# A change to a kernel

A Trainium2 kernel in raw Bass. Each change is traced through the code before it is run; then its result is given, and at the end why.

## The inputs

The reference program's inputs, by name, type and shape:

~~~text
L0_attn_x: float32 [1, 2048, 128]
L0_attn_wq: float32 [128, 128]
L0_attn_wk: float32 [128, 128]
L0_attn_wv: float32 [128, 128]
L0_attn_wo: float32 [128, 128]
L0_attn_w1: float32 [128, 352]
L0_attn_w2: float32 [352, 128]
L0_attn_w3: float32 [128, 352]
L0_attn_ln1_g: float32 [128]
L0_attn_ln1_b: float32 [128]
L0_attn_ln2_g: float32 [128]
L0_attn_ln2_b: float32 [128]
L0_ffn_gate_W: float32 [128, 8]
L0_ffn_mlp_W1: float32 [4, 128, 512]
L0_ffn_mlp_b1: float32 [4, 512]
L0_ffn_mlp_W2: float32 [4, 512, 128]
L0_ffn_mlp_b2: float32 [4, 128]
L0_ffn_kan_ln_g0: float32 [4, 128]
L0_ffn_kan_ln_b0: float32 [4, 128]
L0_ffn_kan_sl_W0: float32 [4, 1024, 256]
L0_ffn_kan_sl_b0: float32 [4, 256]
L0_ffn_kan_ln_g1: float32 [4, 256]
L0_ffn_kan_ln_b1: float32 [4, 256]
L0_ffn_kan_sl_W1: float32 [4, 2048, 128]
L0_ffn_kan_sl_b1: float32 [4, 128]
~~~

## The kernel

This version passes the check below. Parts that the changes do not touch are left out, as marked.

~~~python
from contextlib import ExitStack
import numpy as np
import concourse.bass as bass
from concourse import mybir
ALU = mybir.AluOpType
ACT = mybir.ActivationFunctionType
AX = mybir.AxisListType
F32 = mybir.dt.float32
BF16 = mybir.dt.bfloat16
F16 = mybir.dt.float16
I32 = mybir.dt.int32
U32 = mybir.dt.uint32
P = 128
T = 2048
NT = T // P
C = 128
NE = 8
# ... lines 18 to 41 left out
    sb, sem = k.sb, k.sem
# ... lines 43 to 78 left out
    sb = k.sb
# ... lines 80 to 96 left out
def moe_weights(nc, k, ctx, n):
    sb = lambda name, shape: ctx.enter_context(nc.sbuf_tensor(f"{name}_{n}", shape, F32))
# ... lines 99 to 119 left out
    q.dma_start(k.kan_w1[:, e], a.kan_sl_W1[e].rearrange("(c p g) o -> p c g o", p=P, g=G)
                ).then_inc(k.kan_loaded[n][e], 16)
N_MLP = E2 + 3
EARLY = 1
FOLDS = (G.bit_length() - 1) + ((F2C * G).bit_length() - 1)
def route(nc, k, a, n):
# ... lines 126 to 132 stand in the diff
        st = sb("st", [P, NT, 6])
        mv = sb("mv", [P, NT, 2])
        var_eps = sb("var_eps", [P, NT])
        var_eps2 = sb("var_eps2", [P, NT])
        rstd = sb("rstd", [P, NT])
        rstd2 = sb("rstd2", [P, NT])
# ... lines 139 to 142 left out
        prob = sb("prob", [P, NT, NE])
# ... lines 144 to 158 left out
        at = sb("at", [P, TOPK, NT])
# ... lines 160 to 192 left out
        with nc.Block() as block:
            @block.vector
            def _(dve):
# ... lines 196 to 213 left out
                for t in range(NT):
                    last = nc.vector.tensor_scalar(xn[:, t], k.xs[:, t], mv[:, t, 0:1], rstd[:, t:t + 1],
                                                   ALU.subtract, ALU.mult)
# ... lines 217 to 223 left out
                nc.vector.tensor_tensor(below[:], logit[:], bc(top[:], 2, NE),
                                        ALU.subtract).then_inc(below_ready, 1)
# ... lines 226 to 249 left out
                link(nc.vector.tensor_tensor(base[:], blocks_up_to[:], blocks[:], ALU.subtract))
# ... lines 251 to 253 left out
                link(nc.vector.tensor_tensor(up_to[:], up_to[:], tile_sum[:], ALU.subtract))
# ... lines 255 to 302 left out
                link(nc.vector.tensor_tensor(weighed[:], prob[:], chosen[:], ALU.mult))
                nc.vector.tensor_tensor(tmp[:], pick[:], bc(prob[:], 1, TOPK), ALU.mult)
# ... lines 305 to 318 left out
            def _(sp):
                if n == 0:
                    sp.dma_start(k.xs[:], a.x[0].rearrange("(t p) c -> p t c", p=P)).then_inc(k.x_loaded, 16)
                    load_shared(sp, k, a)
                load_mlps(sp, k, a, n)
                load_kan(sp, k, a, n, 0)
                rows = k.x_rows.rearrange("(h t p) c -> h p t c", h=2, p=P)
                sp.wait_ge(xn_ready, NT)
                sp.dma_start(rows[0], xn[:]).then_inc(k.rows_in_dram[n], 16)
                load_kan(sp, k, a, n, 1)
                sp.wait_ge(xh_ready, NT)
                sp.dma_start(rows[1], xh[:]).then_inc(k.rows_in_dram[n], 16)
                load_kan(sp, k, a, n, 2)
                load_kan(sp, k, a, n, 3)
                sp.wait_ge(k.rows_in_dram[n], 32)
            @block.gpsimd
            def _(pool):
                if n == 0:
                    make_constants(pool, k)
                    pool.wait_ge(k.const_made, k.N_CONST)
                pool.wait_ge(var_ready, 1)
                nc.gpsimd.tensor_tensor(rstd[:], var_eps[:], k.minus_half[:], ALU.pow).then_inc(rstd_ready, 1)
                pool.wait_ge(var_ready, 2)
                nc.gpsimd.tensor_tensor(rstd2[:], var_eps2[:], k.minus_half[:], ALU.pow).then_inc(rstd_ready, 1)
                if n == 0:
                    pool.wait_ge(k.kan_loaded[0][E2 - 1], 16 * 2)
                    by_rows = k.kan_w1[:, E2 - 1].rearrange("p c g o -> p (c g) o")
                    done = 0
                    for src, dst, rows in ((k.kan_w0[:, E2 - 1], fold0, G), (by_rows, fold1, F2C * G)):
                        while rows > 1:
                            rows //= 2
                            nc.gpsimd.tensor_tensor(dst[:, 0:rows], src[:, 0:rows], src[:, rows:2 * rows],
                                                    ALU.add).then_inc(folded, 1)
                            done += 1
                            pool.wait_ge(folded, done)
                            src = dst
                    assert done == FOLDS
# ... lines 356 to 407 left out
            def _(act):
                for g in range(NT // 4):
                    act.wait_ge(xT_ready, g + 1)
                    nc.scalar.copy(xnT[:, g * 4 * P:(g + 1) * 4 * P], xT_ps[g % 2][:]).then_inc(xT_copied, 1)
                act.wait_ge(rstd_ready, 2)
                for t in range(NT):
                    nc.scalar.activation(xh[:, t], xn[:, t], ACT.Copy, scale=rstd2[:, t:t + 1]).then_inc(xh_ready, 1)
                act.wait_ge(below_ready, 1)
                nc.scalar.activation(prob[:], below[:], ACT.Exp).then_inc(prob_ready, 1)
def load_experts(nc, eng, row):
    return nc.values_load_multi_w_load_instructions(
        row, engines=[eng.engine], min_val=0, max_val=E2 - 1,
        skip_runtime_bounds_check_because="the table counts the experts that end before a block, E2 - 1 at most")[1]
def mlp_blocks(nc, k, a, n):
# ... lines 422 to 428 stand in the diff
        hT = sb("m_hT", [P, FC, P])
        y = [sb(f"m_y{u}", [P, C]) for u in range(2)]
        rows_now = [sb(f"m_rows_now{u}", [P, 2], I32) for u in range(2)]
        xT_ps = ps("m_xT_ps", [P, P])
        z_ps = ps("m_z_ps", [P, F])
        zT_ps = ps("m_zT_ps", [P, FC, P])
        y_ps = ps("m_y_ps", [P, C])
        loaded, stored = ([sem(f"m_{x}{u}") for u in range(2)] for x in ("loaded", "stored"))
        turned, xT_ready = sem("m_turned"), sem("m_xT_ready")
        z_done, z_ready, zT_done = sem("m_z_done"), sem("m_z_ready"), sem("m_zT_done")
        hT_ready, y_done, y_ready, y_free = sem("m_hT_ready"), sem("m_y_done"), sem("m_y_ready"), sem("m_y_free")
        cleared, noted, rows_ready = sem("m_cleared"), sem("m_noted"), sem("m_rows_ready")
        def pairs(eng):
            return eng.value_load(k.n_pairs[0:1, 0:1], min_val=1, max_val=(MAXB + 2) // 2)
        def experts(eng, ii):
            return load_experts(nc, eng, k.experts[0:1, 0, bass.ds(ii, 1)])
        with nc.Block() as block:
            @block.gpsimd
            def _(pool):
                end = pairs(pool)
                def gather(u, rows):
                    pool.indirect_dma_start(
                        x_in[u][:], None, k.x_rows,
                        bass.IndirectOffsetOnAxis(ap=rows.bitcast(U32), axis=0)).then_inc(loaded[u], 16)
                def one_round(i, ii, u, first):
                    pool.wait_ge(turned, i + 2)
                    if not first:
                        pool.wait_ge(stored[u], ii * 16)
# ... lines 457 to 464 left out
                    pool.indirect_dma_start(
                        k.y_rows, bass.IndirectOffsetOnAxis(ap=rows_now[u][:, 1:2].bitcast(U32), axis=0),
                        y[u][:], None).then_inc(stored[u], 16)
# ... lines 468 to 476 left out
                for u in range(2):
                    pool.wait_ge(loaded[u], end * 16 + (32 - 16 * u))
                    pool.wait_ge(stored[u], end * 16)
                    pool.sem_inc(noted, 1)
            @block.tensor
            def _(pe):
                end = pairs(pe)
                def turn(u, nth):
                    pe.wait_ge(loaded[u], nth * 16)
# ... lines 486 to 513 left out
            def _(dve):
                end = pairs(dve)
                nc.vector.memset(hT[:], 0.0).then_inc(cleared, 1)
                dve.wait_ge(turned, 1)
                nc.vector.tensor_copy(xT[:], xT_ps[:]).then_inc(xT_ready, 1)
                with dve.Fori(0, end) as ii:
                    e_pair = experts(dve, ii)
                    for u in range(2):
                        i = 2 * ii + u
                        e_last, e = e_pair[u], e_pair[u + 1]
                        dve.wait_ge(z_done, i + 1)
                        nc.vector.tensor_tensor(z[:], z_ps[:], k.mlp_b1[:, bass.ds(e, 1)],
                                                ALU.add).then_inc(z_ready, 1)
                        dve.wait_ge(turned, i + 2)
                        nc.vector.tensor_copy(xT[:], xT_ps[:]).then_inc(xT_ready, 1)
                        dve.wait_ge(y_done, i + 1)
                        dve.wait_ge(y_free, i + 1)
                        nc.vector.tensor_tensor(y[u][:], y_ps[:], k.mlp_b2[:, bass.ds(e_last, 1)],
                                                ALU.add).then_inc(y_ready, 1)
            @block.scalar
            def _(act):
                end = pairs(act)
                act.wait_ge(cleared, 1)
                act.preload_act_table(ACT.Gelu)
                act.sem_inc(hT_ready, 1)
                with act.Fori(0, end) as ii:
                    for u in range(2):
                        act.wait_ge(zT_done, 2 * ii + u + 1)
                        nc.scalar.activation(hT[:], zT_ps[:], ACT.Gelu).then_inc(hT_ready, 1)
def kan_blocks(nc, k, a, n):
# ... lines 544 to 550 stand in the diff
        basis0 = sb("k_basis0", [P, G, P])
        z = sb("k_z", [P, F2])
        st = sb("k_st", [P, 6])
        mv = sb("k_mv", [P, 2])
        var_eps = sb("k_var_eps", [P, 1])
        rstd = sb("k_rstd", [P, 1])
        zn = sb("k_zn", [P, F2])
        h1T = sb("k_h1T", [P, F2C, P])
        tanh1 = sb("k_tanh1", [P, G, F2C, P])
        basis1 = sb("k_basis1", [P, G, F2C, P])
        y = [sb(f"k_y{u}", [P, C]) for u in range(2)]
        rows_now = [sb(f"k_rows_now{u}", [P, 2], I32) for u in range(2)]
        rows_first = sb("k_rows_first", [P, LEAD - 1, 2], I32)
        xT_ps = ps("k_xT_ps", [P, P])
        z_ps = ps("k_z_ps", [P, F2])
        znT_ps = ps("k_znT_ps", [P, F2C, P])
        y_ps = ps("k_y_ps", [P, C])
        loaded, stored = ([sem(f"k_{x}{u}") for u in range(2)] for x in ("loaded", "stored"))
        turned, h0_ready = sem("k_turned"), sem("k_h0_ready")
        tanh0_done, basis0_ready = sem("k_tanh0_done"), sem("k_basis0_ready")
        tanh1_done, basis1_ready = sem("k_tanh1_done"), sem("k_basis1_ready")
        z_done, z_ready, stats_done, var_ready = sem("k_z_done"), sem("k_z_ready"), sem("k_stats_done"), sem("k_var_ready")
        mean_ready, rstd_ready, zn_ready = sem("k_mean_ready"), sem("k_rstd_ready"), sem("k_zn_ready")
        znT_done, h1_ready = sem("k_znT_done"), sem("k_h1_ready")
        y_done, y_ready, y_free = sem("k_y_done"), sem("k_y_ready"), sem("k_y_free")
        noted, rows_ready = sem("k_noted"), sem("k_rows_ready")
        H0, H1 = 2, 4
        G0, G1 = G // H0, G // H1
# ... lines 579 to 582 left out
        with nc.Block() as block:
            @block.gpsimd
            def _(pool):
# ... lines 586 to 590 left out
                def gather(u, rows):
                    pool.indirect_dma_start(
                        x_in[u][:], None, k.x_rows,
                        bass.IndirectOffsetOnAxis(ap=rows.bitcast(U32), axis=0)).then_inc(loaded[u], 16)
                def one_round(i, ii, u, first):
                    pool.wait_ge(turned, i + 2)
                    if not first:
                        pool.wait_ge(stored[u], ii * 16)
# ... lines 599 to 609 left out
                    pool.indirect_dma_start(
                        k.y_rows, bass.IndirectOffsetOnAxis(ap=rows_now[u][:, 1:2].bitcast(U32), axis=0),
                        y[u][:], None).then_inc(stored[u], 16)
# ... lines 613 to 623 left out
                for u in range(2):
                    pool.wait_ge(loaded[u], end * 16 + (32 - 16 * u))
                    pool.wait_ge(stored[u], end * 16)
                    pool.sem_inc(noted, 1)
            @block.tensor
            def _(pe):
                end = pairs(pe)
                def turn(u, nth):
                    pe.wait_ge(loaded[u], nth * 16)
# ... lines 633 to 669 left out
            def _(dve):
# ... lines 671 to 684 left out
                with dve.Fori(0, end) as ii:
                    e_pair = experts(dve, ii)
                    for u in range(2):
# ... lines 688 to 691 left out
                        for h in range(H1):
                            if h == H1 - 1:
                                dve.wait_ge(z_done, i + 1)
                                nc.vector.tensor_tensor(z[:], k.kan_b0[:, bass.ds(e, 1)], z_ps[:],
                                                        ALU.subtract).then_inc(z_ready, 1)
# ... lines 697 to 709 left out
                        nc.vector.tensor_scalar(zn[:], z[:], mv[:, 0:1], rstd[:], ALU.subtract,
# ... lines 711 to 720 left out
                        nc.vector.tensor_tensor(y[u][:], k.kan_b1[:, bass.ds(e_last, 1)], y_ps[:],
                                                ALU.subtract).then_inc(y_ready, 1)
# ... lines 723 to 740 left out
                            if g % G1 == G1 - 1:
                                ins.then_inc(tanh1_done, 1)
                        act.wait_ge(h0_ready, i + 2)
                        act.wait_ge(basis0_ready, H0 * i + H0)
                        tanh0_parts()
def combine(nc, k, a, n, out):
# ... lines 747 to 754 stand in the diff
            @block.scalar
            def _(act):
                for g, part in enumerate(parts):
                    act.dma_start(got[:, 1, part], rows[:, 1, part]).then_inc(loaded[g], 16)
            @block.vector
            def _(dve):
                for g in range(NT // PART):
                    dve.wait_ge(loaded[g], 16 * TOPK)
                    for j in range(TOPK):
                        for t in range(g * PART, (g + 1) * PART):
                            last = nc.vector.scalar_tensor_tensor(k.xs[:, t], got[:, j, t], k.weight[:, j, t:t + 1],
                                                                  k.xs[:, t], ALU.mult, ALU.add)
                        if j == 0:
                            last.then_inc(first_added, 1)
                            dve.wait_ge(first_added, g + 1)
                    last.then_inc(x_ready, 1)
            @block.sync
            def _(sp):
                for g, part in enumerate(parts):
                    sp.dma_start(got[:, 0, part], rows[:, 0, part]).then_inc(loaded[g], 16)
                if out is not None:
                    tiles = out[0].rearrange("(t p) c -> p t c", p=P)
                    for g, part in enumerate(parts):
                        sp.wait_ge(x_ready, g + 1)
                        sp.dma_start(tiles[:, part], k.xs[:, part]).then_inc(k.stored_out, 16)
                    sp.wait_ge(k.stored_out, 16 * (NT // PART))
def moe(nc, k, a, n, out=None):
    with ExitStack() as ctx:
        moe_weights(nc, k, ctx, n)
        route(nc, k, a, n)
        mlp_blocks(nc, k, a, n)
        kan_blocks(nc, k, a, n)
        combine(nc, k, a, n, out)
NH = 16
# ... lines 789 to 804 left out
    link(last)
    for t in range(NT):
        last = dve.bn_aggr(mv[:, t], st[:, t])
    link(last)
    dve.tensor_scalar(var_eps[:], mv[:, :, 1], EPS, None, ALU.add).then_inc(ready, 1)
def project(nc, k, a, s):
# ... lines 811 to 817 stand in the diff
        n1T = sb("n1T", [P, T])
        w = sb("w", [P, 3, C])
        wp = sb("wp", [P, 4, C])
        cos = sb("cos", [P, T])
        sin = sb("sin", [P, T])
        st = sb("st", [P, NT, 6])
        mv = sb("mv", [P, NT, 2])
        rstd_sq = sb("rstd_sq", [P, NT])
        scale = sb("scale", [P, NT])
        var_eps = sb("var_eps", [P, NT])
        rstd = sb("rstd", [P, 2, NT])
        part = sb("part", [P, 2, PARTS, 2 * W4], BF16)
        by_cos = sb("by_cos", [P, W4])
        by_sin = sb("by_sin", [P, W4])
        turned_ = sb("turned", [P, W4])
        rest = sb("rest", [P, W4])
        vrest = sb("vrest", [P, W4])
        vrest2 = sb("vrest2", [P, W4])
        nT_ps = ps("nT_ps", [P, W4])
        q_ps = [[ps(f"q_ps{x}{y}", [P, W4]) for y in range(2)] for x in range(2)]
        v_ps = ps("v_ps", [P, 4, C])
        loaded, w_swapped, var_ready, rstd_ready = sem("loaded"), sem("w_swapped"), sem("var_ready"), sem("rstd_ready")
        n1_ready, nT_done, nT_ready = sem("n1_ready"), sem("nT_done"), sem("nT_ready")
        qk_done, qk_used, v_done, v_used = sem("qk_done"), sem("qk_used"), sem("v_done"), sem("v_used")
        rot_ready, hi_ready, rest_ready, mid_ready = sem("rot_ready"), sem("hi_ready"), sem("rest_ready"), sem("mid_ready")
        parts_ready, k_cleared, q_cleared = sem("parts_ready"), sem("k_cleared"), sem("q_cleared")
        parts_out = [sem(f"parts_out{x}") for x in range(2)]
        v_set, k_ones = sem("v_set"), sem("k_ones")
        stacked = [sem("stacked"), k.sem("stacked_by_pool")]
        v_hi, v_rest, v_mid, v_rest2, v_split = sem("v_hi"), sem("v_rest"), sem("v_mid"), sem("v_rest2"), sem("v_split")
        step = sem("step")
        parts_dram = nc.dram_tensor("qk_parts", [2, 2, PARTS, HD * PAIRS, T], BF16, kind="Internal").ap()
        NU = 2 * NCH
        def key_rows(r0, r1, odd):
            return s.k_stack[r0:r1].bitcast(F32).rearrange("r (p two) t -> r two p t", two=2)[:, odd]
        def half(g):
            return slice((g % 2) * W4, (g % 2 + 1) * W4)
        def load_stack(q, odd, h, x, loaded_by_q):
            cols = slice(2 * h * W4, 2 * (h + 1) * W4)
# ... lines 857 to 868 left out
        with nc.Block() as block:
            @block.sync
            def _(sp):
                sp.dma_start(w[:, 0], a.wq).then_inc(loaded, 16)
                sp.dma_start(w[:, 1], a.wk).then_inc(loaded, 16)
                sp.dma_start(w[:, 2], a.wv).then_inc(loaded, 16)
                sp.dma_start(k.ln_vec[:], a.attn_ln).then_inc(loaded, 16)
                sp.dma_start(cos[:], a.cos).then_inc(loaded, 16)
                sp.dma_start(sin[:], a.sin).then_inc(loaded, 16)
# ... lines 878 to 882 left out
                def store_parts(h, x):
                    cols = slice(2 * h * W4, 2 * (h + 1) * W4)
# ... lines 885 to 929 left out
            def _(dve):
# ... lines 931 to 935 left out
                nc.vector.tensor_copy(s.ident16[:], k.ident[:]).then_inc(s.ident16_ready, 1)
# ... lines 937 to 941 left out
                for t in range(NT):
                    nc.vector.tensor_scalar(s.res[:, t], k.xs[:, t], mv[:, t, 0:1], rstd[:, 0, t:t + 1],
                                            ALU.subtract, ALU.mult)
                dve.wait_ge(rstd_ready, 2)
                link(nc.vector.tensor_tensor(scale[:], rstd[:, 0], rstd[:, 1], ALU.mult))
                for t in range(NT):
                    nc.vector.tensor_scalar(n1[:, t], k.xs[:, t], mv[:, t, 0:1], scale[:, t:t + 1],
                                            ALU.subtract, ALU.mult).then_inc(n1_ready, 1)
                dve.wait_ge(loaded, 16 * 6)
# ... lines 951 to 959 left out
                def values(g):
                    dst = s.v_parts[:, g * 4 + 1:(g + 1) * 4 + 1]
                    by_head = lambda x: x.rearrange("p (t h d) -> p t h d", t=4, h=NH)
                    dve.wait_ge(v_done, g + 1)
                    v = v_ps[:].rearrange("p t (h d) -> p t h d", h=NH)
                    link(nc.vector.tensor_copy(dst[:, :, :, 0:HD], v))
                    nc.vector.tensor_tensor(by_head(vrest[:]), v, dst[:, :, :, 0:HD], ALU.subtract).then_inc(v_used, 1)
                    dve.wait_ge(v_used, g + 1)
                    link(nc.vector.tensor_copy(dst[:, :, :, HD:2 * HD], by_head(vrest[:])))
                    link(nc.vector.tensor_tensor(dst[:, :, :, 2 * HD:3 * HD], by_head(vrest[:]),
                                                 dst[:, :, :, HD:2 * HD], ALU.subtract))
                def last_part(u):
                    x, g = 1 - u % 2, u // 2
                    dve.wait_ge(mid_ready, u + 1)
                    nc.vector.tensor_tensor(part[:, x, 2, half(g)], rest[:], part[:, x, 1, half(g)],
                                            ALU.subtract).then_inc(parts_ready, 1)
                for u in range(NU):
                    x, g = 1 - u % 2, u // 2
                    cols = slice(g * W4, (g + 1) * W4)
# ... lines 979 to 985 left out
                    if u % 2 == 0:
                        values(g)
# ... lines 988 to 991 left out
                    nc.vector.tensor_tensor(rest[:], turned_[:], part[:, x, 0, half(g)],
                                            ALU.subtract).then_inc(rest_ready, 1)
                last_part(NU - 1)
            @block.scalar
            def _(act):
                def chunk_T(g):
                    act.wait_ge(nT_done, g + 1)
                    nc.scalar.activation(n1T[:, g * W4:(g + 1) * W4], nT_ps[:], ACT.Identity,
# ... lines 1000 to 1006 left out
                act.wait_ge(loaded, 16 * 6)
# ... lines 1008 to 1019 left out
            def _(pe):
# ... lines 1021 to 1029 left out
                for u in range(NU):
# ... lines 1031 to 1039 left out
                                                    start=True, stop=True)
                        last.then_inc(v_done, 1)
                    if u >= 2:
                        pe.wait_ge(qk_used, u - 1)
                    nc.tensor.matmul(q_ps[x][0][:], wp[:, x], n1T[:, g * W4:(g + 1) * W4], start=True, stop=True)
                    nc.tensor.matmul(q_ps[x][1][:], wp[:, 2 + x], n1T[:, g * W4:(g + 1) * W4], start=True,
                                     stop=True).then_inc(qk_done, 1)
# ... lines 1047 to 1053 stand in the diff
        mpart = sb("mpart", [NH, PARTS, T], BF16)
        NG = NH // QK_G
        scored, reduced = sem("scored"), sem("reduced")
        mT_done, mT_ready = sem("mT_done"), sem("mT_ready")
        hi, rest1, mid, low, out_done, in_done = (sem("hi"), sem("rest1"), sem("mid"), sem("low"), sem("out_done"),
                                                 sem("in_done"))
        m_dram = nc.dram_tensor("m_parts", [PARTS, NH, T], BF16, kind="Internal").ap()
        with ExitStack() as psctx:
            sc_ps = [psctx.enter_context(nc.psum_tensor(f"x_sc_ps{g}", [P, QK_G, 2 * P], F32)) for g in range(NG)]
            with nc.Block() as block:
                @block.tensor
                def _(pe):
                    pe.wait_ge(s.mask_set, 3)
                    pe.wait_ge(s.ident16_ready, 1)
                    def scores(i, first):
                        keys = P if first else 2 * P
                        for g in range(NG):
                            if not first:
                                pe.wait_ge(reduced, i * NG + g - NG + 1)
                            for b in range(QK_G // 2):
                                h = g * QK_G + 2 * b
                                bank = sc_ps[g][:, 2 * b:2 * b + 2, 2 * P - keys:]
                                nc.tensor.matmul(bank, s.ident16[:], s.mask[:, :, 2 * P - keys:],
                                                 start=True, stop=False)
                                for j in range(2):
                                    q = s.q_stack[:, h // 2, bass.ds(i * P, P)]
                                    kk = s.k_stack[:, h + j, bass.ds(i * P - (keys - P), keys)]
                                    last = nc.tensor.matmul(bank[:, j], q, kk, start=False, stop=(j == 1))
                            last.then_inc(scored, 1)
                    scores(0, True)
                    with pe.Fori(1, NT) as i:
                        scores(i, False)
                @block.vector
                def _(dve):
                    def reduce(i, first):
                        for g in range(NG):
                            dve.wait_ge(scored, i * NG + g + 1)
                            src = sc_ps[g][:, :, P:] if first else sc_ps[g][:]
                            dst = minus_max[:, bass.ds(i, 1), g * QK_G:(g + 1) * QK_G]
                            nc.vector.tensor_reduce(dst, src, AX.X, ALU.max, negate=True).then_inc(reduced, 1)
# ... lines 1094 to 1099 stand in the diff
            def _(pe):
                for t in range(NT):
                    last = nc.tensor.transpose(mT_ps[t // 4][:, (t % 4) * P:(t % 4 + 1) * P], minus_max[:, t],
                                               k.ident[:])
                    if t % 4 == 3:
                        last.then_inc(mT_done, 1)
            @block.vector
            def _(dve):
                for g in range(NT // 4):
                    dve.wait_ge(mT_done, g + 1)
                    last = nc.vector.tensor_copy(mT[:, g * 4 * P:(g + 1) * 4 * P], mT_ps[g][:])
                last.then_inc(mT_ready, 1)
                dve.wait_ge(mT_ready, 1)
                nc.vector.tensor_copy(mpart[:, 0], mT[:]).then_inc(hi, 1)
                dve.wait_ge(hi, 1)
                nc.vector.tensor_tensor(mrest[:], mT[:], mpart[:, 0], ALU.subtract).then_inc(rest1, 1)
                dve.wait_ge(rest1, 1)
                nc.vector.tensor_copy(mpart[:, 1], mrest[:]).then_inc(mid, 1)
                dve.wait_ge(mid, 1)
                nc.vector.tensor_tensor(mpart[:, 2], mrest[:], mpart[:, 1], ALU.subtract).then_inc(low, 1)
            @block.sync
            def _(sp):
                sp.wait_ge(low, 1)
                sp.dma_start(m_dram.rearrange("r h t -> h r t"), mpart[:]).then_inc(out_done, 16)
                sp.wait_ge(out_done, 16)
                for odd in range(2):
                    row = 64 * odd + M_ROW
                    sp.dma_start(s.q_stack[row:row + PARTS, :, 0:T],
                                 m_dram.rearrange("r (p two) t -> two r p t", two=2)[odd]).then_inc(in_done, 16)
                sp.wait_ge(in_done, 32)
def attend(nc, k, a, s):
# ... lines 1131 to 1137 stand in the diff
        prob = [prob_bufs[0], prob_bufs[1], prob_bufs[2], prob_bufs[1]]
        hi = [sb(f"hi{u}", [P, NH, 2 * P], F16) for u in range(2)]
        low = [sb(f"low{u}", [P, NH, 2 * P], F16) for u in range(2)]
        total = sb("total", [P, NH, HD])
        inv = sb("inv", [P, NH])
        sc_ps = [ps(f"sc_ps{g}", [P, QK_G, 2 * P]) for g in range(2)]
        o_ps = [ps(f"o_ps{u}", [P, NH, VW]) for u in range(2)]
        scored, exp_done, out_done = sem("scored"), sem("exp_done"), sem("out_done")
        hi_act, hi_dve = sem("hi_act"), sem("hi_dve")
        low_pool, low_dve = sem("low_pool"), sem("low_dve")
        total_ready, inv_ready, att_ready = sem("total_ready"), sem("inv_ready"), sem("att_ready")
        cleared = sem("cleared")
        def head_slice(g):
            return slice(g * QK_G, (g + 1) * QK_G)
        def all_rounds(eng, one_round):
            for j in range(2):
                one_round(j, j, first=(j == 0), second=(j == 1))
            with eng.Fori(1, NT // 2) as jj:
                for u in range(2):
                    one_round(2 * jj + u, u, first=False, second=False)
        with nc.Block() as block:
# ... lines 1159 to 1168 stand in the diff
                        for m, (p_, tile) in enumerate(terms):
                            last = nc.tensor.matmul(o_ps[u][:, h], p_, s.v_parts[:, bass.ds(tile, 1), h],
                                                    start=(m == 0), stop=(m == 3))
                    last.then_inc(out_done, 1)
                def one_round(j, u, first, second):
                    for g in range(NG):
                        if g >= 2 or not first:
# ... lines 1176 to 1185 left out
                        if not first:
                            if g == 0 and not second:
                                pe.wait_ge(att_ready, j - 1)
                            values(j - 1, 1 - u, g)
                pe.wait_ge(cleared, 2)
                pe.sem_inc(att_ready, 1)
                all_rounds(pe, one_round)
                pe.wait_ge(att_ready, NT - 1)
                for g in range(NG):
                    values(NT - 1, 1, g)
            @block.scalar
            def _(act):
# ... lines 1198 to 1208 stand in the diff
                    if not first:
                        act.wait_ge(out_done, j * NG + g - 3)
                    nc.scalar.copy(hi[u][:, head_slice(g)], prob[g][:]).then_inc(hi_act, 1)
                def one_round(j, u, first, second):
                    exp(j, 0, first)
# ... lines 1214 to 1229 stand in the diff
                def round_off(j, u, g, first):
                    dve.wait_ge(exp_done, j * NG + g + 1)
                    if not first:
# ... lines 1233 to 1242 stand in the diff
                    dve.wait_ge(out_done, j * NG + NG)
                    sums = o_ps[u][:, :, 0:PARTS * HD].rearrange("p h (r d) -> p h d r", r=PARTS)
                    nc.vector.tensor_reduce(total[:], sums, AX.X, ALU.add).then_inc(total_ready, 1)
                    nc.vector.reciprocal(inv[:], o_ps[u][:, :, PARTS * HD]).then_inc(inv_ready, 1)
                    dve.wait_ge(total_ready, j + 1)
                    dve.wait_ge(inv_ready, j + 1)
                    nc.vector.tensor_tensor(
                        s.att[:, bass.ds(j, 1)].rearrange("p t (h d) -> p (t h) d", h=NH), total[:],
                        bc(inv[:], 2, HD), ALU.mult).then_inc(att_ready, 1)
# ... lines 1252 to 1260 stand in the diff
                nc.vector.memset(low[1][:].bitcast(F32), 0.0).then_inc(cleared, 1)
                all_rounds(dve, one_round)
                normalize(NT - 2, 0)
                dve.wait_ge(att_ready, NT)
                normalize(NT - 1, 1)
def finish_attention(nc, k, a, s):
# ... lines 1267 to 1273 stand in the diff
        st = sb("st", [P, NT, 6])
        mv = sb("mv", [P, NT, 2])
        var_eps = sb("var_eps", [P, NT])
        rstd = sb("rstd", [P, NT])
        n2 = [sb(f"n2{u}", [P, 4, C]) for u in range(2)]
        n2T = [sb(f"n2T{u}", [P, W4]) for u in range(2)]
        gate = sb("gate", [P, 3, W4])
        hid = [sb(f"hid{u}", [P, 3, W4]) for u in range(2)]
        T_ps = [ps(f"T_ps{u}", [P, W4]) for u in range(2)]
        w_ps = [ps(f"w_ps{u}", [P, 4, C]) for u in range(2)]
        u1_ps = [ps(f"u1_ps{x}", [P, W4]) for x in range(2)]
        u3_ps = [ps(f"u3_ps{x}", [P, W4]) for x in range(2)]
# ... lines 1286 to 1290 left out
        y_done, h_added, x_ready = sem("y_done"), sem("h_added"), sem("x_ready")
        def chunk(g):
            return slice(4 * g, 4 * g + 4)
        with nc.Block() as block:
            @block.tensor
            def _(pe):
# ... lines 1297 to 1330 left out
                def by_w2(g):
# ... lines 1332 to 1334 left out
                    else:
                        pe.wait_ge(x_ready, g - 1)
# ... lines 1337 to 1380 left out
            def _(pool):
                for g in range(NCH):
                    pool.wait_ge(var_ready, g + 1)
                    nc.gpsimd.tensor_tensor(rstd[:, chunk(g)], var_eps[:, chunk(g)], k.minus_half[:, chunk(g)],
                                            ALU.pow).then_inc(rstd_ready, 1)
            @block.vector
            def _(dve):
                def normalize(g):
# ... lines 1389 to 1391 left out
                    for t in range(4):
                        at = 4 * g + t
                        last = nc.vector.tensor_scalar(n2[g % 2][:, t], s.res[:, at], mv[:, at, 0:1],
                                                       rstd[:, at:at + 1], ALU.subtract, ALU.mult)
# ... lines 1396 to 1417 left out
                def add_ffn(g):
                    dve.wait_ge(y_done, g + 1)
                    nc.vector.tensor_tensor(k.xs[:, chunk(g)], k.xs[:, chunk(g)], w_ps[g % 2][:],
                                            ALU.add).then_inc(x_ready, 1)
# ... lines 1422 to 1433 left out
def attention(nc, k, a):
    with ExitStack() as ctx:
        sb = lambda name, shape, dt=F32: ctx.enter_context(nc.sbuf_tensor(f"s_{name}", shape, dt))
        s = Names()
        s.res = sb("res", [P, NT, C])
        s.wo = sb("wo", [P, C])
        s.w1 = sb("w1", [P, HID])
        s.w3 = sb("w3", [P, HID])
        s.w2 = sb("w2", [P, 3, C])
        k.ln_vec = sb("ln_vec", [P, 4])
        s.tail_loaded, s.mask_set = k.sem("tail_loaded"), k.sem("mask_set")
        s.ident16_ready, s.prob_free = k.sem("ident16_ready"), k.sem("prob_free")
        with ExitStack() as stacks:
            sb2 = lambda name, shape, dt=F32: stacks.enter_context(nc.sbuf_tensor(f"s_{name}", shape, dt))
            s.att = None
            s.q_stack = sb2("q_stack", [P, PAIRS, T + P], BF16)
            s.k_stack = sb2("k_stack", [P, NH, T], BF16)
            s.v_parts = sb2("v_parts", [P, NT + 1, NH, VW], BF16)
            s.mask = sb2("mask", [P, 2, 2 * P], BF16)
            s.ident16 = sb2("ident16", [P, P], BF16)
            project(nc, k, a, s)
            maxima(nc, k, a, s)
# ... lines 1456 to 1491 stand in the diff
        "L0_ffn_kan_ln_b0", "L0_ffn_kan_sl_W0", "L0_ffn_kan_sl_b0", "L0_ffn_kan_ln_g1", "L0_ffn_kan_ln_b1",
        "L0_ffn_kan_sl_W1", "L0_ffn_kan_sl_b1"]
def kernel(**inputs):
    import concourse.bacc as bacc
    from concourse.bass_utils import run_bass_kernel_spmd
    nc = bacc.Bacc("TRN2", target_bir_lowering=False, num_devices=1)
# ... lines 1498 to 1521 left out
~~~

## The check

Each version is built for the chip and then run in the instruction-level simulator with its race detector on. The run must end, and the outputs must be finite and agree with the reference within bounds. A version can fail by a data race, a semaphore race, a deadlock, NaN or inf, wrong values, a read of memory that it has not written, or a refusal by the build. The simulator fills memory that was never written with NaN and refuses most reads of bytes that still belong to an earlier tile.

## Change 1, to the kernel above

~~~diff
--- before.py
+++ after.py
@@ -126,7 +126,7 @@
     with ExitStack() as ctx:
         sb = lambda name, shape, dt=F32: ctx.enter_context(nc.sbuf_tensor(f"{name}_{n}", shape, dt))
         ps = lambda name, shape: ctx.enter_context(nc.psum_tensor(f"{name}_{n}", shape, F32))
-        sem = lambda name: k.phase_sem(f"{name}_{n}")
+        sem = lambda name: k.moe_sem(name)
         xn = sb("xn", [P, NT, C])
         xnT = sb("xnT", [P, NT * P])
         xh = sb("xh", [P, NT, C])
@@ -422,7 +422,7 @@
     with ExitStack() as ctx:
         sb = lambda name, shape, dt=F32: ctx.enter_context(nc.sbuf_tensor(f"{name}_{n}", shape, dt))
         ps = lambda name, shape: ctx.enter_context(nc.psum_tensor(f"{name}_{n}", shape, F32))
-        sem = lambda name: k.phase_sem(f"{name}_{n}")
+        sem = lambda name: k.moe_sem(name)
         x_in = [sb(f"m_x_in{u}", [P, C]) for u in range(2)]
         xT = sb("m_xT", [P, P])
         z = sb("m_z", [P, F])
@@ -544,7 +544,7 @@
     with ExitStack() as ctx:
         sb = lambda name, shape, dt=F32: ctx.enter_context(nc.sbuf_tensor(f"{name}_{n}", shape, dt))
         ps = lambda name, shape: ctx.enter_context(nc.psum_tensor(f"{name}_{n}", shape, F32))
-        sem = lambda name: k.phase_sem(f"{name}_{n}")
+        sem = lambda name: k.moe_sem(name)
         x_in = [sb(f"k_x_in{u}", [P, C]) for u in range(2)]
         h0T = sb("k_h0T", [P, P])
         tanh0 = sb("k_tanh0", [P, G, P])
@@ -747,8 +747,8 @@
     PART = 4
     with ExitStack() as ctx:
         got = ctx.enter_context(nc.sbuf_tensor(f"got_{n}", [P, TOPK, NT, C], F32))
-        loaded = [k.phase_sem(f"got_loaded{g}_{n}") for g in range(NT // PART)]
-        first_added, x_ready = (k.phase_sem(f"{x}_{n}") for x in ("first_added", "x_ready"))
+        loaded = [k.moe_sem(f"got_loaded{g}") for g in range(NT // PART)]
+        first_added, x_ready = (k.moe_sem(x) for x in ("first_added", "x_ready"))
         rows = k.y_rows[0:TOPK * T].rearrange("(j t p) c -> p j t c", j=TOPK, p=P)
         parts = [slice(g * PART, (g + 1) * PART) for g in range(NT // PART)]
         with nc.Block() as block:
@@ -811,7 +811,7 @@
     with ExitStack() as ctx:
         sb = lambda name, shape, dt=F32: ctx.enter_context(nc.sbuf_tensor(f"a_{name}", shape, dt))
         ps = lambda name, shape: ctx.enter_context(nc.psum_tensor(f"a_{name}", shape, F32))
-        sem = lambda name: k.phase_sem(f"a_{name}")
+        sem = lambda name: k.sem(f"a_{name}")
         W4 = 4 * P
         NCH = NT // 4
         n1 = sb("n1", [P, NT, C])
@@ -1047,7 +1047,7 @@
 def maxima(nc, k, a, s):
     with ExitStack() as ctx:
         sb = lambda name, shape, dt=F32: ctx.enter_context(nc.sbuf_tensor(f"x_{name}", shape, dt))
-        sem = lambda name: k.phase_sem(f"x_{name}")
+        sem = lambda name: k.sem(f"x_{name}")
         minus_max = sb("minus_max", [P, NT, NH])
         mT = sb("mT", [NH, T])
         mrest = sb("mrest", [NH, T])
@@ -1094,6 +1094,10 @@
                     reduce(0, True)
                     with dve.Fori(1, NT) as i:
                         reduce(i, False)
+                @block.gpsimd
+                def _(pool):
+                    for used in k.moe_sems.values():
+                        pool.sem_clear(used)
         mT_ps = [ctx.enter_context(nc.psum_tensor(f"x_mT_ps{g}", [NH, 4 * P], F32)) for g in range(NT // 4)]
         with nc.Block() as block:
             @block.tensor
@@ -1131,7 +1135,7 @@
     with ExitStack() as ctx:
         sb = lambda name, shape, dt=F32: ctx.enter_context(nc.sbuf_tensor(f"p_{name}", shape, dt))
         ps = lambda name, shape: ctx.enter_context(nc.psum_tensor(f"p_{name}", shape, F32))
-        sem = lambda name: k.phase_sem(f"p_{name}")
+        sem = lambda name: k.sem(f"p_{name}")
         NG = NH // QK_G
         assert NG == 4
         prob_bufs = [sb(f"prob{g}", [P, QK_G, 2 * P]) for g in range(3)]
@@ -1159,10 +1163,7 @@
             @block.tensor
             def _(pe):
                 def values(j, u, g):
-                    if g == 0:
-                        pe.wait_ge(low_pool, j + 1)
-                    else:
-                        pe.wait_ge(low_dve, j * 3 + g)
+                    pe.wait_ge(low_dve if g % 2 else low_pool, j * 2 + g // 2 + 1)
                     for h in range(g * QK_G, (g + 1) * QK_G):
                         terms = [(x[w_][:, h, c * P:(c + 1) * P], tile)
                                  for w_, c, tile in ((1 - u, 1, j), (u, 0, j + 1)) for x in (hi, low)]
@@ -1198,11 +1199,13 @@
                 def exp(j, g, first):
                     act.wait_ge(scored, j * NG + g + 1)
                     if g == 0 and not first:
-                        act.wait_ge(low_pool, j)
+                        act.wait_ge(low_pool, j * 2 - 1)
                     if g == 1 and not first:
-                        act.wait_ge(low_dve, j * 3)
+                        act.wait_ge(low_dve, j * 2)
+                    if g == 2 and not first:
+                        act.wait_ge(low_pool, j * 2)
                     if g == 3:
-                        act.wait_ge(low_dve, j * 3 + 1)
+                        act.wait_ge(low_dve, j * 2 + 1)
                     nc.scalar.activation(prob[g][:], sc_ps[g % 2][:], ACT.Exp).then_inc(exp_done, 1)
                 def round_off(j, u, g, first):
                     act.wait_ge(exp_done, j * NG + g + 1)
@@ -1214,16 +1217,19 @@
                     exp(j, 1, first)
                     round_off(j, u, 0, first)
                     exp(j, 2, first)
-                    round_off(j, u, 2, first)
                     exp(j, 3, first)
                 act.preload_act_table(ACT.Exp)
                 all_rounds(act, one_round)
             @block.gpsimd
             def _(pool):
                 def one_round(j, u, first, second):
-                    pool.wait_ge(hi_act, j * 2 + 1)
-                    nc.gpsimd.tensor_tensor(low[u][:, head_slice(0)], prob[0][:], hi[u][:, head_slice(0)],
-                                            ALU.subtract).then_inc(low_pool, 1)
+                    for g in (0, 2):
+                        if g == 0:
+                            pool.wait_ge(hi_act, j + 1)
+                        else:
+                            pool.wait_ge(hi_dve, j * 3 + 2)
+                        nc.gpsimd.tensor_tensor(low[u][:, head_slice(g)], prob[g][:], hi[u][:, head_slice(g)],
+                                                ALU.subtract).then_inc(low_pool, 1)
                 all_rounds(pool, one_round)
             @block.vector
             def _(dve):
@@ -1233,10 +1239,7 @@
                         dve.wait_ge(out_done, j * NG + g - 3)
                     nc.vector.tensor_copy(hi[u][:, head_slice(g)], prob[g][:]).then_inc(hi_dve, 1)
                 def remainder(j, u, g):
-                    if g == 2:
-                        dve.wait_ge(hi_act, j * 2 + 2)
-                    else:
-                        dve.wait_ge(hi_dve, j * 2 + (g + 1) // 2)
+                    dve.wait_ge(hi_dve, j * 3 + g)
                     nc.vector.tensor_tensor(low[u][:, head_slice(g)], prob[g][:], hi[u][:, head_slice(g)],
                                             ALU.subtract).then_inc(low_dve, 1)
                 def normalize(j, u):
@@ -1252,9 +1255,9 @@
                 def one_round(j, u, first, second):
                     round_off(j, u, 1, first)
                     remainder(j, u, 1)
+                    round_off(j, u, 2, first)
                     if not first and not second:
                         normalize(j - 2, u)
-                    remainder(j, u, 2)
                     round_off(j, u, 3, first)
                     remainder(j, u, 3)
                 nc.vector.memset(hi[1][:].bitcast(F32), 0.0).then_inc(cleared, 1)
@@ -1267,7 +1270,7 @@
     with ExitStack() as ctx:
         sb = lambda name, shape, dt=F32: ctx.enter_context(nc.sbuf_tensor(f"f_{name}", shape, dt))
         ps = lambda name, shape: ctx.enter_context(nc.psum_tensor(f"f_{name}", shape, F32))
-        sem = lambda name: k.phase_sem(f"f_{name}")
+        sem = lambda name: k.sem(f"f_{name}")
         W4 = 4 * P
         NCH = NT // 4
         attT = [sb(f"attT{u}", [P, W4]) for u in range(2)]
@@ -1456,36 +1459,25 @@
             s.att = sb2("att", [P, NT, C])
             attend(nc, k, a, s)
             finish_attention(nc, k, a, s)
-def phase_semaphores(nc, k, ctx):
-    k.phase_sems = []
-    def phase_sem(name):
-        k.phase_sems.append(ctx.enter_context(nc.semaphore(name)))
-        return k.phase_sems[-1]
-    k.phase_sem = phase_sem
-def clear_phase_semaphores(nc, k):
-    with nc.Block() as block:
-        @block.gpsimd
-        def _(pool):
-            for s in k.phase_sems:
-                pool.sem_clear(s)
 def macaron(nc, a, out):
     with ExitStack() as ctx:
         k = Names()
         k.sb = lambda name, shape, dt=F32: ctx.enter_context(nc.sbuf_tensor(name, shape, dt))
         k.sem = lambda name: ctx.enter_context(nc.semaphore(name))
+        k.moe_sems = {}
+        def moe_sem(name):
+            if name not in k.moe_sems:
+                k.moe_sems[name] = k.sem(name)
+            return k.moe_sems[name]
+        k.moe_sem = moe_sem
         k.x_rows = nc.dram_tensor("x_rows", [2 * T, C], F32, kind="Internal").ap()
         k.y_rows = nc.dram_tensor("y_rows", [ROWS_OUT, C], F32, kind="Internal").ap()
         k.xs = k.sb("xs", [P, NT, C])
         constants(nc, k)
         moe_tensors(nc, k)
-        with ExitStack() as first:
-            phase_semaphores(nc, k, first)
-            moe(nc, k, a, 0)
-            attention(nc, k, a)
-            clear_phase_semaphores(nc, k)
-        with ExitStack() as second:
-            phase_semaphores(nc, k, second)
-            moe(nc, k, a, 1, out)
+        moe(nc, k, a, 0)
+        attention(nc, k, a)
+        moe(nc, k, a, 1, out)
 _INS = ["L0_attn_x", "L0_attn_wq", "L0_attn_wk", "L0_attn_wv", "L0_attn_wo", "L0_attn_w1", "L0_attn_w2",
         "L0_attn_w3", "L0_attn_ln1_g", "L0_attn_ln1_b", "L0_attn_ln2_g", "L0_attn_ln2_b", "L0_ffn_gate_W",
         "L0_ffn_mlp_W1", "L0_ffn_mlp_b1", "L0_ffn_mlp_W2", "L0_ffn_mlp_b2", "L0_ffn_kan_ln_g0",
~~~

### Trace

1. Hunks in order.
   - `route`, `mlp_blocks`, `kan_blocks`, `combine`: semaphores come from `k.moe_sem(name)`, shared by n=0 and n=1.
   - `project`, `maxima`, `attend`, `finish_attention`: they use `k.sem` with prefixes a_, x_, p_, f_.
   - `maxima`, first block: a gpsimd stream clears every entry of `k.moe_sems`.
   - `values`: waits become `low_dve if g % 2 else low_pool`, at `j * 2 + g // 2 + 1`.
   - `exp`: new counts for g=0, 1, 3 and a new wait at g=2.
   - ACT round: `round_off(j, u, 2)` goes. The pool now does remainders 0 and 2. DVE does roundings 1, 2, 3 and remainders 1, 3.
   - `macaron`: phase stacks and the old clearing block go, and the `moe_sem` cache comes.
   - No tile shape and no SBUF or PSUM allocation changes.

2. Increments per attention round j.
   - ACT: one `hi_act`, total j+1.
   - DVE: `hi_dve` 3j+1 (g=1), 3j+2 (g=2), 3j+3 (g=3); `low_dve` 2j+1 (g=1), 2j+2 (g=3).
   - Pool: `low_pool` 2j+1 (g=0), 2j+2 (g=2).
   - Each has one incrementing engine, so none of these waits can be met by a different engine's increment.

3. Does each remainder see its rounding? Pool g=0 waits `hi_act >= j+1`: 1, 8, 16 for j=0, 7, 15, the ACT copy of that round. Pool g=2 waits `hi_dve >= 3j+2`: 2, 23, 47, the g=2 copy. DVE's `dve.wait_ge(hi_dve, j * 3 + g)` gives 3j+1 and 3j+3, its own g=1 and g=3 copies. The same-engine read after write has its semaphore.

4. Does the pool see `prob[2]`? It has no `exp_done` wait of its own. The g=2 copy on DVE follows `exp_done >= 4j+3`, and the pool waits for that copy, so the Exp write is ordered through it. For g=0 the path is ACT's wait on `exp_done >= 4j+1`, then `hi_act`.

5. Do the matmuls see both parts? `values(j, u, g)` waits for 2j+1 in `low_pool` (g=0), 2j+1 in `low_dve` (g=1), 2j+2 in `low_pool` (g=2), 2j+2 in `low_dve` (g=3). Each is exactly the matching remainder, which itself waited for the matching `hi`. The other buffer, from round j-1, is older on the same counters. At j=0 it is the cleared buffer 1, covered by `pe.wait_ge(cleared, 2)`. The last call, j=15, wants 31, 31, 32, 32, and sixteen rounds produce 32 on each.

6. Can Exp overwrite a `prob` buffer too soon? g=0 needs the pool's g=0 read of round j-1, count 2j-1: matched. g=2 needs the pool's g=2 read, count 2j: matched by the added wait, and the DVE copy read came before that pool instruction. g=1 reuses the buffer of g=3 (`prob_bufs[1]`), last read at `low_dve` 2j: matched. g=3 reuses it within the round after remainder 1, count 2j+1: matched. At j=0 only the g=3 wait exists, with value 1, and it is reachable.

7. Can `hi[u]` or `low[u]` be overwritten while matmuls read it? Round j rewrites what `values(j-1)` last read. DVE waits `out_done >= 4j+g-3`; for the moved g=2 that is 4j-1, the third group of `values(j-1)`. The pool's g=2 write follows this copy. ACT's g=0 wait is 4j-3. Round 1 thereby also writes after the memsets, since `values(0)` ran after `cleared`.

8. Does the new order form a cycle? Round 0: ACT does exp 0, exp 1, round_off 0, exp 2. DVE rounds g=1 and subtracts, then rounds g=2. Exp 3 needs `low_dve` 1, already given, then DVE finishes g=3. None needs a matmul of `values`.
   - Middle, j=8: DVE round_off 1 needs `out_done` 30, so `values(7)` g=0 and g=1, wanting `low_pool` 15 and `low_dve` 15, made in round 7. Round_off 2 needs 31, so `low_pool` 16, also round 7. `normalize(6)` needs `out_done` 28, from PE round 7. Round_off 3 needs 32, so `low_dve` 16, round 7 again.
   - Exp 3 needs `low_dve` 17, given before `normalize`.
   - PE's `att_ready >= 7` needs the initial increment plus `normalize(0..5)`; `normalize(5)` sits in DVE round 7. No edge points forward.
   - The PE lines between scores and values (1176 to 1185) are left out; they are unchanged, and `exp_done` and `scored` keep their order and totals.

9. `normalize` moved after round_off 2. It uses `total`, `inv`, `o_ps[u]` and `att`, none touched by that rounding. Its internal waits `total_ready` and `inv_ready` at j+1 stay. PE reuses `o_ps` after `att_ready >= j-1`, as counted in step 8. From one normalize to the next, the g=1 rounding waits for `out_done` of `values(j-1, 1)`, issued behind PE's `att_ready` wait, so `total` is free again. For the last pair of Fori and tail calls, normalize(13) and normalize(14), the reuse is on one engine in FIFO order, with `remainder 3` waiting on a later DVE increment between them.

10. Removed waits: the PE's `low_dve` `j*3+g`, DVE's `hi_act` `j*2+2`, and ACT's second rounding with its `out_done` wait. The last two belonged to group 2 on the old engines, and step 7 shows the `out_done` one replaced on DVE. `hi_act` is now read only by the pool in the printed lines.

11. Are the pool operands legal? `low` is fp16 SBUF, `prob` fp32 SBUF, `hi` fp16 SBUF, the kind of operation g=0 had. No PSUM operand appears, which matters because the Trainium skill's PSUM page bars GpSimd from it.

12. Does the second `moe` start from zero? All its names were created in `moe(nc, k, a, 0)`, and the clear loop runs over `k.moe_sems.values()` when `maxima` is built, after that. So `xn_ready >= NT`, `y_free >= i+1` and `loaded[g] >= 32` in layer 1 count from 0. `rows_in_dram[n]` and `kan_loaded[n]` are indexed by n and need no clear.

13. Could a late increment or wait meet the clear? Gathers and scatters are drained by `pool.wait_ge(loaded[u], ...)` and `pool.wait_ge(stored[u], end * 16)`, and combine's loads by `dve.wait_ge(loaded[g], 16 * TOPK)`. `x_ready` has no waiter at n=0; its last increment is an engine's, followed by the ends of combine's block and project's block. Project and the other streams of the clearing block use only a_, x_ and k semaphores. Layer 1 begins several blocks later. Ordering rests on the block boundaries, which tile reuse between phases needs too.

14. Name sharing: a name used in two MoE phases would now be one semaphore. Printed mlp names begin with m_, kan names with k_; combine has `got_loaded0..3`, `first_added`, `x_ready`; route's printed ones (`xn_ready`, `xh_ready`, `xT_ready`, `xT_copied`, `var_ready`, `rstd_ready`, `below_ready`, `prob_ready`, `folded`) do not match them. The rest of route's list is left out. The simultaneous count stays what the first phase held, so the semaphore limit sees no growth.

15. Weighing. No printed line leaves an access unordered, and every changed count matches its producer. The riskiest new access is the pool's g=2 remainder reading `prob[2]` and `hi[u]`, closed by `pool.wait_ge(hi_dve, j * 3 + 2)` and guarded from overwrite by `act.wait_ge(low_pool, j * 2)`. What remains is the early clear, a semaphore-race risk only if block ends did not order it. The forecast is a pass.

Verdict before the run: it passes the check (chance of passing: 88 in 100).

### Result

The version failed with a semaphore race.

~~~text
SemaphoreRace: Pool (I-5366) drains, which waits for semaphore $135 m_loaded1 to reach 368, the software DGE's count for the DMAs it queued on it, but the semaphore is at 192 after being decremented or cleared without a dma_reset: on hardware Pool is still waiting (dma_reset the semaphore before clearing it).
~~~

## Trying a fix

Pool's drain expects 368 on `m_loaded1`, but the semaphore reads 192. The closing wait is `end * 16 + (32 - 16 * u)`, so u=1 gives `end * 16 + 16`. The 192 therefore fits `end` = 11 in layer 1, and the missing 176 fits `end` = 10 in layer 0. `sem = lambda name: k.moe_sem(name)` gives both layers one semaphore. `pool.sem_clear(used)` zeroes its value between them, but not the software DGE's count. Steps 12 and 13 considered only the value and late increments. `m_stored`, `k_loaded` and `k_stored` have the same slip. One repair: layer 1's Pool DMAs on semaphores the software DGE has not counted, and layer 0's left uncleared. No reset call is printed. Eight of `project`'s semaphores are dead before the clear and can serve layer 1 without adding to the total.

~~~diff
--- before.py
+++ after.py
@@ -434,5 +434,5 @@
         zT_ps = ps("m_zT_ps", [P, FC, P])
         y_ps = ps("m_y_ps", [P, C])
-        loaded, stored = ([sem(f"m_{x}{u}") for u in range(2)] for x in ("loaded", "stored"))
+        loaded, stored = ([(sem if n else k.sem)(f"m_{x}{u}_{n}") for u in range(2)] for x in ("loaded", "stored"))
         turned, xT_ready = sem("m_turned"), sem("m_xT_ready")
         z_done, z_ready, zT_done = sem("m_z_done"), sem("m_z_ready"), sem("m_zT_done")
@@ -566,5 +566,5 @@
         znT_ps = ps("k_znT_ps", [P, F2C, P])
         y_ps = ps("k_y_ps", [P, C])
-        loaded, stored = ([sem(f"k_{x}{u}") for u in range(2)] for x in ("loaded", "stored"))
+        loaded, stored = ([(sem if n else k.sem)(f"k_{x}{u}_{n}") for u in range(2)] for x in ("loaded", "stored"))
         turned, h0_ready = sem("k_turned"), sem("k_h0_ready")
         tanh0_done, basis0_ready = sem("k_tanh0_done"), sem("k_basis0_ready")
@@ -839,6 +839,6 @@
         loaded, w_swapped, var_ready, rstd_ready = sem("loaded"), sem("w_swapped"), sem("var_ready"), sem("rstd_ready")
         n1_ready, nT_done, nT_ready = sem("n1_ready"), sem("nT_done"), sem("nT_ready")
-        qk_done, qk_used, v_done, v_used = sem("qk_done"), sem("qk_used"), sem("v_done"), sem("v_used")
-        rot_ready, hi_ready, rest_ready, mid_ready = sem("rot_ready"), sem("hi_ready"), sem("rest_ready"), sem("mid_ready")
+        qk_done, qk_used, v_done, v_used = (k.moe_sem(f"m_{x}{u}_1") for x in ("loaded", "stored") for u in range(2))
+        rot_ready, hi_ready, rest_ready, mid_ready = (k.moe_sem(f"k_{x}{u}_1") for x in ("loaded", "stored") for u in range(2))
         parts_ready, k_cleared, q_cleared = sem("parts_ready"), sem("k_cleared"), sem("q_cleared")
         parts_out = [sem(f"parts_out{x}") for x in range(2)]
~~~

Layer 0's eight DMA semaphores keep their values and are never used again. `project` creates the eight for layer 1, `maxima` clears them, and layer 1's DMAs start from value and DGE count zero. The semaphore total does not grow. The new risk is clearing compute semaphores just after `project`, whose block end must order their last increments, as it already does for the MoE ones. A left-out Pool DMA on one of them, or a hidden later fault, remains possible. Chance of passing: 86 in 100.

The patched version passed the check.

The run bears out that Pool's drains complete once layer 1's gathers and scatters count on semaphores that layer 0's DMAs never used; the patched version was not run on a chip. It cures the fault and gives up no overlap, only full sharing of MoE semaphores: eight of `project`'s now double as layer 1's. The left-out lines could have hidden a Pool DMA of `project` on those eight; the pass speaks against it, since such a DMA would have left a count that layer 1's drain could not meet after the clear. The `k_` hunks were not tested alone. `got_loaded` needs no mending, since `act` and `sp` issue its DMAs.

## Why change 1 failed

The rule comes from the message: the software DGE keeps its own running count of the DMAs queued on a semaphore, and a `sem_clear` without a `dma_reset` zeroes the semaphore but not that count.

The kernel before change 1 also cleared without `dma_reset`, but the second layer then made new semaphores with `_{n}` names. Whether those got other hardware numbers is not printed.

That a chip would hang rests on the message alone.

The trace in hindsight. Step 12 fell short by what it left out. Its sentence "So `xn_ready >= NT`, `y_free >= i+1` and `loaded[g] >= 32` in layer 1 count from 0" is true of the three it names, and no printed Pool-issued DMA increments any of them. For the gather and scatter semaphores the step took a zero semaphore as a complete reset. Step 13 did visit the Pool gathers and scatters, but asked only whether increments had landed before the clear. They had: `pool.wait_ge(loaded[u], end * 16 + (32 - 16 * u))` holds. So step 15's "What remains is the early clear, a semaphore-race risk only if block ends did not order it" named the wrong remaining risk.

The printed code showed the pattern: `indirect_dma_start(...).then_inc(loaded[u], 16)` on Pool, a bare `sem_clear`, then the same cached object from `moe_sem` in `moe(nc, k, a, 1, out)`. The patched version breaks it at the last link, because the cache hands layer 1 an object that no layer 0 DMA has used.

The attention counts in steps 2 to 8 hold on recount.

To carry over. When a change reuses a semaphore across phases with a clear between, check who increments it: one that Pool-issued DMAs incremented before the clear needs a remedy such as a `dma_reset` before the clear, or its own semaphore per phase, or no clear and waits that count on from the old value, even when every DMA has landed.
